# A change to a kernel

A Trainium2 kernel in Tile. Each change is traced through the code before it is run; then its result is given, and at the end why.

## The inputs

From the reference program:

~~~python
kernel_name = 'mk_gnn_preln_d4_gnn_r16_a962d7'
~~~

The reference program's inputs, by name, type and shape:

~~~text
x: float32 [6250, 128]
src: int32 [100000]
dst: int32 [100000]
edge_attr_3: float32 [100000, 3]
L0_gnn_W1: float32 [128, 128]
L0_gnn_b1: float32 [128]
L0_gnn_W2: float32 [128, 128]
L0_gnn_b2: float32 [128]
L2_gnn_W: float32 [128, 128]
L2_gnn_b: float32 [128]
L3_gnn_W1: float32 [131, 128]
L3_gnn_b1: float32 [128]
L3_gnn_W2: float32 [128, 128]
L3_gnn_b2: float32 [128]
L3_gnn_gamma: float32 [128]
L3_gnn_beta: float32 [128]
~~~

## The kernel

This version passes the check below. Parts that the changes do not touch are left out, as marked.

~~~python
from contextlib import ExitStack
import concourse.bass as bass
import concourse.tile as tile
from concourse import mybir
from concourse.masks import make_identity
F32 = mybir.dt.float32
F16 = mybir.dt.float16
I32 = mybir.dt.int32
AF = mybir.ActivationFunctionType
ALU = mybir.AluOpType
AX = mybir.AxisListType
PSUM = bass.MemoryType.PSUM
DRAM = bass.MemoryType.DRAM
P = 128
N = 6250
E = 100000
NC = 49
NP = NC * P
NT = 784
NTR = 782
GT = 16
NG = NT // GT
PAD = 48
GW = 224
CAPS = 8
DC = 16
SL = 32
LAG = 3
# ... lines 29 to 35 stand in the diff
EPS = 1e-5
LNMAX = 11.5
TSC = 1024.0
WN = 5
SB = 240
SBW = SB // WN
NW = N // WN
# ... lines 43 to 49 stand in the diff
AH = 7
ZG = 2 * LAG + 3
EXTRA = 0
PUMP = 1
class Gnn:
    def __init__(self, ctx, tc, io):
        self.ctx, self.tc, self.nc, self.io = ctx, tc, tc.nc, io
    def setup(self):
# ... lines 58 to 64 left out
        for k, sh in enumerate((0, 1, P)):
# ... lines 66 to 91 left out
        nc.vector.tensor_scalar(self.niotap, self.iotap, -1.0, None, op0=ALU.mult)
# ... lines 93 to 155 left out
        for _ in steps:
            pass
    def moments(self, x):
# ... lines 159 to 161 left out
        mv = nd.tile([P, 2], F32, name="mv")
# ... lines 163 to 167 left out
        rs = nd.tile([P, 1], F32, name="rs")
        nc.vector.reciprocal(rs, sd)
        return mv[:, 0:1], rs
    def layernorm(self, out, x):
        m, rs = yield from self.moments(x)
        self.nc.vector.tensor_scalar(out, x, m, rs, op0=ALU.subtract, op1=ALU.mult)
    def ln_relu(self, out, x, sc=1.0):
        m, rs = yield from self.moments(x)
# ... lines 176 to 180 left out
        self.nc.scalar.activation(out, x, AF.Relu, scale=rs, bias=b)
# ... lines 182 to 198 left out
    def pn(self, n=1):
        return self.psn.tile([P, 4 * P], F32, name="pn")[:, :n * P]
# ... lines 201 to 212 left out
    def degrees(self):
        nc, cp = self.nc, self.cp
        sd = cp.tile([P, NC], F32, name="dsq")
        nc.scalar.activation(sd, self.deg, AF.Sqrt, bias=self.ones[:, 0:1])
# ... lines 217 to 225 left out
        def times(name, t, k):
            o = cp.tile([P, NC], F32, name=name)
            nc.vector.tensor_scalar(o, t, k, None, op0=ALU.mult)
# ... lines 229 to 233 left out
    def pow2(self, name, w, b):
# ... lines 235 to 238 left out
        pw = self.pn()
        nc.tensor.matmul(pw, self.ones, aw, start=True, stop=True)
        nc.vector.scalar_tensor_tensor(ab, pw, LNMAX, ab, op0=ALU.mult, op1=ALU.add)
        m = self.nd.tile([P, 1], F32, name="sd")
        nc.vector.tensor_reduce(m, ab, axis=AX.X, op=ALU.max)
        nc.vector.tensor_scalar(m, m, 1e-30, 2.0 ** -15, op0=ALU.max, op1=ALU.mult)
        r = self.nd.tile([P, 1], F32, name="rs")
# ... lines 246 to 248 left out
        nc.vector.tensor_scalar(dn, up, -1.0, float(0x7F000000), op0=ALU.mult, op1=ALU.add)
# ... lines 250 to 253 left out
    def prep0_slow(self, c):
        v = self.nd.tile([P, P], F32, name="v")
        self.nc.vector.tensor_scalar(v, self.h[c], self.dinv[:, c:c + 1], None, op0=ALU.mult)
        self.store(0, c, v)
    def first_moments(self, dp, xa):
        nc = self.nc
        mv = dp.tile([P, NC, 2], F32, name="mva")
        for c in range(NC):
            st = self.nd.tile([P, 6], F32, name="st0", bufs=4)
            nc.vector.bn_stats(st, xa[:, c, :])
            nc.vector.bn_aggr(mv[:, c, :], st)
        return mv
    def prep0(self, dp, mv, xa, za):
        nc = self.nc
        rs, b = dp.tile([P, NC], F32, name="rsa"), dp.tile([P, NC], F32, name="ba")
        nc.scalar.activation(rs, mv[:, :, 1], AF.Sqrt, bias=self.eps)
        nc.vector.reciprocal(rs, rs)
        nc.vector.tensor_mul(rs, rs, self.d_up0)
# ... lines 272 to 278 stand in the diff
            else:
                nc.vector.tensor_scalar(v, xa[:, c, :], rs[:, c:c + 1], b[:, c:c + 1], op0=ALU.mult, op1=ALU.add)
                nc.scalar.activation(za[:, c, :P], v, AF.Relu)
                nc.vector.scalar_tensor_tensor(za[:, c, P:], v, 0.0, za[:, c, :P], op0=ALU.max, op1=ALU.subtract)
            if c % 7 == 6:
                a = c - 6
                nc.sync.dma_start(self.tabs[0][a * P:(a + 7) * P, :].rearrange("(c p) d -> p c d", p=P), za[:, a:a + 7, :])
    def fin_gcn1(self, c, aT):
        nc, nd = self.nc, self.nd
        pn = self.pn()
        nc.tensor.matmul(pn, aT, self.w01, start=True, stop=True)
        yield
        y = nd.tile([P, P], F32, name="y")
        nc.vector.scalar_tensor_tensor(y, pn, self.d_dn0[:, c:c + 1], self.b01, op0=ALU.mult, op1=ALU.add)
# ... lines 293 to 296 left out
    def fin_gcn2(self, c, aT):
        nc, nd = self.nc, self.nd
        x = self.load_x(0, c)
        pn = self.pn()
        nc.tensor.matmul(pn, aT, self.w02, start=True, stop=True)
        yield
        y = nd.tile([P, P], F32, name="y")
        nc.vector.scalar_tensor_tensor(y, pn, self.d_dn1[:, c:c + 1], self.b02, op0=ALU.mult, op1=ALU.add)
# ... lines 305 to 308 left out
        xc = nd.tile([P, P], F32, name="xc") if self.split else self.h[c]
        yield from self.capnorm(xc, h)
        self.store(2, c, xc)
        if self.split:
            yield
            pt = self.pn()
            nc.tensor.transpose(pt, xc, self.ident)
            ub = nd.tile([P, 2, P], F16, name="ub")
            nc.scalar.mul(ub[:, 0, :], xc, USC)
            yield
            xt = nd.tile([P, P], F32, name="s")
            nc.scalar.copy(xt, pt)
            nc.sync.dma_start(self.xt[c], xt)
            nc.vector.scalar_tensor_tensor(ub[:, 1, :], xc, USC, ub[:, 0, :], op0=ALU.mult, op1=ALU.subtract)
# ... lines 323 to 329 left out
    def fin_mean(self, c, aT):
        nc, nd = self.nc, self.nd
        x = self.load_x(2, c)
        pn = self.pn()
        nc.tensor.matmul(pn, aT, self.w2, start=True, stop=True)
# ... lines 335 to 349 left out
        pg = self.pn()
        nc.tensor.matmul(pg, hT, self.w31a, start=True, stop=True)
        yield
        gt = nd.tile([P, P], F32, name="v")
        if self.split:
            nc.vector.scalar_tensor_tensor(gt, pg, self.up3, self.b31u, op0=ALU.mult, op1=ALU.add)
            yield
            z = self.zg[:, c, :, :]
            nc.scalar.copy(z[:, 0, :], gt)
# ... lines 359 to 363 left out
    def fin_mlp(self, c, aT):
        nc, nd = self.nc, self.nd
        x = self.load_x(3, c)
        pn = self.pn()
        nc.tensor.matmul(pn, aT, self.w32, start=True, stop=True)
# ... lines 369 to 371 left out
        nc.vector.tensor_add(s, pn, h)
        y = nd.tile([P, P], F32, name="y")
        nc.vector.scalar_tensor_tensor(y, self.b32, self.deg[:, c:c + 1], s, op0=ALU.mult, op1=ALU.add)
# ... lines 375 to 381 left out
    def fast(self):
# ... lines 383 to 385 left out
        with tc.tile_pool(name="node", bufs=NDB) as self.nd, tc.tile_pool(name="zparts", bufs=1) as zp, ExitStack() as ctx:
            xa = zp.tile([P, NC, P], F32, name="xa")
            za = zp.tile([P, NC, 2 * P], F16, name="za")
            zb = [xa[:, c, :].bitcast(F16).rearrange("p (a b) -> p a b", a=2) for c in range(NC)]
            for k, a in enumerate(range(0, NC, 7)):
                (nc.sync if k % 2 else nc.scalar).dma_start(
                    xa[:, a:a + 7, :], self.io["x"][a * P:(a + 7) * P, :].rearrange("(c p) d -> p c d", p=P))
            wt = ctx.enter_context(tc.tile_pool(name="win", bufs=1))
            with tc.tile_pool(name="deg", bufs=1) as dp:
                self.count(dp)
                self.offsets(dp)
            self.sum_pools(ctx)
# ... lines 398 to 405 stand in the diff
            self.windows_and_sum()
            self.route_prep()
            self.mlp_prep()
            self.zp = zb
            self.fast_sum(1, DENSE[1], self.fin_gcn2)
        self.zput = None
        ctx0 = self.ctx.enter_context(ExitStack())
        if True:
            zp = ctx0.enter_context(tc.tile_pool(name="zrows", bufs=1))
            self.zt = zp.tile([P, ZG * GT * P], F32, name="zt")
# ... lines 416 to 421 left out
            with ExitStack() as ctx:
                self.nd = ctx.enter_context(tc.tile_pool(name="node", bufs=NDB))
# ... lines 424 to 426 left out
                self.zp = [za[:, c, :].rearrange("p (a b) -> p a b", a=2) for c in range(NC)]
                self.fast_sum(3, DENSE[2], self.fin_mean)
        self.nd = ctx0.enter_context(tc.tile_pool(name="node", bufs=NDB))
        self.fast_mlp()
        ctx0.close()
    def count(self, tmp):
        nc = self.nc
        HW, B = 14, 112
# ... lines 435 to 441 left out
        nc.gpsimd.iota(hb, pattern=[[8, NG], [0, GT]], base=-3, channel_multiplier=0)
# ... lines 443 to 447 left out
        HG = NG // 2 + 1
        W = 8 * HG + HW - 8
        self.cnt = tmp.tile([32, 2, 8 * NC + HW - 8], F16, name="cnt")
        with self.tc.tile_pool(name="psd", bufs=1, space=PSUM) as psd:
# ... lines 452 to 474 left out
    def offsets(self, dp):
# ... lines 476 to 481 left out
        pn = self.pn()
# ... lines 483 to 487 left out
        QW = NW // ST
# ... lines 489 to 507 left out
        before = dp.tile([ST, ST], F32, name="bef")
# ... lines 509 to 513 left out
        of = dp.tile([ST, QW], F32, name="of")
# ... lines 515 to 517 left out
    def window_edges(self, wt):
        QW = NW // ST
        run = wt.tile([ST, QW, P, 2], I32, name="run")
# ... lines 521 to 525 left out
    def window_columns(self, wp, wt, run):
        nc = self.nc
        QW = NW // ST
        self.wlo = wp.tile([P, NW], F16, name="wlo")
        self.wcc = wp.tile([P, NW], F16, name="wcc")
        self.wtab = wp.tile([P, NC * WN, WB], F16, name="wtab")
        nc.vector.tensor_copy(self.wtab, self.iota16[:, :NC * WN].unsqueeze(2).to_broadcast([P, NC * WN, WB]))
        wi = wt.tile([ST, QW], I32, name="wi")
        nc.gpsimd.iota(wi, pattern=[[WN, QW]], base=0, channel_multiplier=WN * QW)
        w5 = wt.tile([ST, QW], F32, name="w5")
        nc.vector.tensor_copy(w5, wi)
        H = 2
        for a in range(0, QW, H):
            ks = slice(a, a + H)
            li, lf, d = (wt.tile([ST, H, P], t, name=n, bufs=2) for n, t in (("wli", I32), ("wlf", F32), ("wd", F32)))
            to, fr = run[:, ks, :, 0], run[:, ks, :, 1]
            nc.vector.tensor_single_scalar(li, fr, P - 1, op=ALU.bitwise_and)
            nc.scalar.copy(lf, li)
            nc.vector.tensor_sub(d, to, w5[:, ks].unsqueeze(2).to_broadcast([ST, H, P]))
            nc.vector.tensor_scalar(to, d, WN - 0.5, 1000.0, op0=ALU.is_gt, op1=ALU.mult)
            nc.vector.tensor_add(d, d, to)
            nc.vector.tensor_single_scalar(fr, fr, 7, op=ALU.logical_shift_right)
            nc.vector.scalar_tensor_tensor(d, fr, float(WN), d, op0=ALU.mult, op1=ALU.add)
            for k in range(H):
                for v, o in ((d, self.wcc), (lf, self.wlo)):
                    pt = self.pn()
                    nc.tensor.transpose(pt[:, :ST], v[:, k, :], self.ident[:ST, :ST])
                    nc.scalar.copy(o.rearrange("p (q k) -> p q k", k=QW)[:, :, a + k], pt[:, :ST])
    def windows_and_sum(self):
        with self.tc.tile_pool(name="psw", bufs=2, space=PSUM) as self.psw, \
                self.tc.tile_pool(name="woh", bufs=3) as self.wop:
            self.fast_sum(0, DENSE[0], self.fin_gcn1, make=True)
    def count_block(self, a, b):
        nc = self.nc
        CW = NC * WN
        for j in range(0, SBW, WB):
# ... lines 562 to 568 left out
            for i in range(0, WB, 2):
# ... lines 570 to 574 left out
                nc.scalar.copy(dst, pw.rearrange("p i h d -> p h i d"))
# ... lines 576 to 582 left out
        oh = pool.tile([P, P], dt, name="oh")
# ... lines 584 to 587 left out
        pg = self.psg.tile([P, GW], F32, name="pg")
        self.nc.tensor.matmul(pg, self.zrow[:, :P], self.zrow[:, :GW], start=True, stop=False, skip_group_check=True)
        return pg
    def scatter(self, pg, j, msg, oh, last=False):
        o = 32 * (j // 4)
        self.nc.tensor.matmul(pg[:, o:o + P], msg, oh, start=False, stop=last, skip_group_check=True)
    def load_counts(self, b, i, end=None):
        for h in [end] if end else range(AH, NC + 1, AH):
            self.nc.sync.dma_start(self.ab[:, i, h - AH:h, :].rearrange("p h d -> p (h d)"), self.amat[b][:, (h - AH) * SB:h * SB])
    def sum_pools(self, ctx):
        tc = self.tc
        def pool(name, bufs, **kw):
            return ctx.enter_context(tc.tile_pool(name=name, bufs=bufs, **kw))
        self.rows_p, self.oh_p = pool("rows", ROWS), pool("oh", 8)
        self.psa, self.psg = pool("psa", 2, space=PSUM), pool("psg", 2, space=PSUM)
        self.acc = pool("acc", 1).tile([P, NP], F32, name="acc")
    def fast_sum(self, k, X, fin, make=False):
        nc, tc, acc = self.nc, self.tc, self.acc
        ab, rp, op, psa = self.ab, self.rows_p, self.oh_p, self.psa
        with ExitStack() as ctx2:
            ctx2.enter_context(tc.manual_schedule(engines={mybir.EngineType.Pool}))
            state, done, full, live = {"rest": X}, set(), set(), []
            def advance():
# ... lines 611 to 616 stand in the diff
                for f in list(live):
                    if next(f, live) is live:
                        live.remove(f)
            def own(ps, c, s, e):
                z = self.zp[c]
                if k == 3:
                    z = rp.tile([P, 2, P], F16, name="own", bufs=3)
                    nc.vector.tensor_scalar(z, self.zp[c], self.isz[:, c:c + 1], None, op0=ALU.mult)
                for i in range(2):
                    nc.tensor.matmul(ps, z[:, i, :], self.ident16[:, s:e], start=False, stop=(i == 1), skip_group_check=True)
            def dense(b, k2, later):
                a = ab[:, k2, :, :]
                if b * SB >= X:
                    return
                ps = psa.tile([P, SB], F32, name="ps")
                for h in range(NC):
                    for i in range(2):
                        nc.tensor.matmul(ps, self.zp[h][:, i, :], a[:, h, :], start=(h == 0 and i == 0), stop=False,
                                         skip_group_check=True)
                    if later is not None and h % AH == AH - 1:
# ... lines 637 to 640 left out
                while n < (b + 1) * SB:
# ... lines 642 to 645 left out
                nc.scalar.copy(acc[:, b * SB:(b + 1) * SB], ps)
                full.add(b)
            def gathered():
                upto = X
                for g in range(max(0, (X - 177) // P), NG):
                    if P * g + 176 <= X:
                        continue
                    pg = self.open_group()
                    for j in range(GT):
                        t = g * GT + j
                        if t >= NTR or 32 * (t // 4) + 80 <= X:
                            continue
                        r = rp.tile([P, 2, P], F16, name="r")
# ... lines 659 to 670 left out
                    upto = e
# ... lines 672 to 698 left out
            for n, b in enumerate(order):
                nxt, later = iter(()), None
                if make:
                    nxt = counts(n + 1)
# ... lines 703 to 722 left out
            while live:
                pump()
    def mlp_prep(self):
        nc, dr = self.nc, self.dr
        BF = mybir.dt.bfloat16
        self.up3, self.dn3 = self.pow2("3", self.w31a, self.b31)
        self.b31u = self.cp.tile([P, P], F32, name="b31u")
        nc.vector.tensor_scalar(self.b31u, self.b31, self.up3, None, op0=ALU.mult)
        self.at3 = dr.tile([3, 3, NT * P], BF, name="at3")
        w3 = dr.tile([3, 3, P], BF, name="w3")
        def parts(pool, v, shape, put):
            for i in range(3):
                h = pool.tile(shape, BF, name="pb")
                nc.scalar.copy(h, v)
# ... lines 737 to 739 left out
        with self.tc.tile_pool(name="parts", bufs=2) as pool:
            w = pool.tile([3, P], F32, name="wf")
            nc.vector.tensor_scalar(w, self.w31b, self.up3[:3, :], None, op0=ALU.mult)
            parts(pool, w, [3, P], lambda i, h: nc.sync.dma_start(w3[i], h))
            Q = NT // 4
            for a in range(0, NT, Q):
# ... lines 746 to 749 left out
                parts(pool, v, [P, 3, Q], lambda i, h: nc.sync.dma_start(row(self.at3[i]), h))
# ... lines 751 to 753 left out
    def fast_mlp(self):
        nc, tc = self.nc, self.tc
        BF, I16 = mybir.dt.bfloat16, mybir.dt.int16
        with ExitStack() as ctx:
            def pool(name, bufs, **kw):
                return ctx.enter_context(tc.tile_pool(name=name, bufs=bufs, **kw))
            one, rp = pool("mlp1", 1), pool("rows", 3)
            pse, psd = pool("pse", 2, space=PSUM), pool("psd", 1, space=PSUM)
            psl, psr = pool("psl", 2, space=PSUM), pool("psr", 1, space=PSUM)
            ring = psr.tile([P, 3 * P], F32, name="ring")
            zero = self.zrow[:, :P]
            for k in range(3):
                nc.tensor.matmul(ring[:, k * P:k * P + P], zero, zero, start=(k == 0), stop=False, skip_group_check=True)
# ... lines 767 to 773 stand in the diff
            def load(g):
                G = Group()
                G.g = g
                G.at = rp.tile([27, GT * P], BF, name="at")
                s = self.at3[:, :, g * GT * P:(g + 1) * GT * P]
                for i in range(3):
# ... lines 780 to 786 stand in the diff
                    si = rp.tile([P, P], I32, name="si")
                    nc.sync.dma_start(si, flat[:, t * P:(t + 1) * P].to_broadcast([P, P]))
                    key = rp.tile([P, P], I16, name="key")
                    nc.vector.tensor_scalar(key, si, self.iotap, None, op0=ALU.subtract)
                    k = (ND * (g % 2) + n) * NC * P // 2
                    m = G.mask[j] = self.zt[:, k:k + NC * P // 2].bitcast(F16).rearrange("p (h e) -> p h e", h=NC)
# ... lines 793 to 795 left out
                return G
            def attributes(G, pe, js):
                for i, j in enumerate(js):
                    nc.tensor.matmul(pe[:, i, :], G.at[:, j * P:(j + 1) * P], self.w27, start=True, stop=True)
            def dense(G):
                if not G.dense:
                    return
                pd = psd.tile([P, ND, P], F32, name="pd")
                for i, j in enumerate(G.dense):
                    nc.tensor.matmul(pd[:, i, :], G.at[:, j * P:(j + 1) * P], self.w27, start=True, stop=False)
                    for h in range(NC):
                        for k in range(2):
                            nc.tensor.matmul(pd[:, i, :], G.mask[j][:, h, :], self.zg[:, h, k, :], start=False,
# ... lines 809 to 811 left out
                n = len(G.dense)
                G.dm = rp.tile([P, ND, P], F32, name="dm", bufs=2)
                nc.scalar.activation(G.dm[:, :n, :], pd[:, :n, :], AF.Gelu, scale=self.dn3)
            def slots(G, js, m):
                for i, j in enumerate(js):
                    self.to_slots(G.pl, j, m[:, i, :], G.ow[0])
            def close(G):
                g = G.g
                for j in range(GT):
                    if g * GT + j >= NTR:
                        i = j % 4 * SL
                        nc.tensor.matmul(G.pl[i:i + SL, j // 4, :], self.zrow[:, :SL], self.zrow[:, :P], start=True, stop=True,
                                         skip_group_check=True)
                sl = rp.tile([P, GT // 4, P], F32, name="sl", bufs=2)
                nc.scalar.copy(sl, G.pl)
                for h in range(2):
                    self.from_slots(ring, g, sl, G.ow[1], h)
                for c in [g - 1] * (g > 0) + [g] * (g == NG - 1):
                    r = ring[:, c % 3 * P:c % 3 * P + P]
                    a = rp.tile([P, P], F32, name="ac")
                    nc.scalar.copy(a, r)
                    if c + 3 < NC:
                        nc.scalar.copy(r, zero)
                    self.fin_mlp(c, a)
            G = load(0)
            for _ in dense(G):
                pass
            late = []
            for g in range(NG):
                nxt = load(g + 1) if g + 1 < NG else None
# ... lines 842 to 849 stand in the diff
                    n = len(js)
                    for i, j in enumerate(js):
                        self.gather(r[:, i, :], self.tab[4], g * GT + j)
                    s = rp.tile([P, 4, P], F32, name="s4")
                    nc.vector.tensor_add(s[:, :n, :], r[:, :n, :], pe[:, :n, :])
                    m = rp.tile([P, 4, P], F32, name="m4")
                    nc.scalar.activation(m[:, :n, :], s[:, :n, :], AF.Gelu, scale=self.dn3)
                    for _ in range(4):
                        next(work, None)
                    for f in late:
                        f()
                    late = [lambda G=G, js=js, m=m: slots(G, js, m)]
                late.append(lambda G=G: close(G))
                for _ in work:
                    pass
                G = nxt
            for f in late:
                f()
    def slot_rows(self, pool, g, k):
        v, n = ((self.rel, GT), (self.slot, GT // 4))[k]
        w = (SL, P)[k]
        o = pool.tile([P, n, w], F32, name=f"os{k}")
        self.nc.vector.tensor_tensor(o, v[:, g * n:(g + 1) * n].unsqueeze(2).to_broadcast([P, n, w]),
                                     self.iota[:, :w].unsqueeze(1).to_broadcast([P, n, w]), op=ALU.is_equal)
        return o
# ... lines 875 to 877 left out
    def from_slots(self, ring, g, sl, ow, h):
        nc = self.nc
        for q in (2 * h, 2 * h + 1):
            o = P * g - PAD + 32 * q
            a, e = max(o, 0), min(o + P, NP)
            while a < e:
# ... lines 884 to 888 left out
    def route_prep(self):
# ... lines 890 to 894 left out
        self.slot = self.cp.tile([P, NT // 4], F32, name="slot")
        for a in range(0, NT, P):
            n = min(P, NT - a)
            pn = self.pn()
            nc.tensor.matmul(pn[:, :n], first, self.dl[:, a:a + n], start=True, stop=True)
            nc.vector.tensor_sub(self.rel[:, a:a + n], self.dl[:, a:a + n], pn[:, :n])
            for i in range(P // SL):
                ps = slice(SL * i, SL * (i + 1))
                nc.vector.tensor_scalar(self.slot[ps, a // 4:(a + n) // 4],
                                        pn[ps, :n].rearrange("p (q i) -> p q i", i=4)[:, :, i],
                                        self.iotap[ps, :], float(-SL * i), op0=ALU.add, op1=ALU.add)
        dloc = self.dr.tile([P, NT], F16, name="dloc")
        with self.tc.tile_pool(name="flat", bufs=1) as fp:
# ... lines 908 to 913 left out
            nc.vector.tensor_scalar(ff, fb, -32.0, float(PAD), op0=ALU.mult, op1=ALU.add)
# ... lines 915 to 926 left out
    def fast_route(self):
# ... lines 928 to 930 left out
        with ExitStack() as ctx:
            zp = ctx.enter_context(tc.tile_pool(name="z", bufs=2 * LAG + 2))
            rp = ctx.enter_context(tc.tile_pool(name="ro", bufs=2))
            pse = ctx.enter_context(tc.tile_pool(name="pse", bufs=2, space=PSUM))
            psl = ctx.enter_context(tc.tile_pool(name="psl", bufs=1, space=PSUM))
            psr = ctx.enter_context(tc.tile_pool(name="psr", bufs=1, space=PSUM))
            rings = [psr.tile([P, 3 * P], F32, name=f"ring{s}") for s in range(3)]
            zero = self.zrow[:, :P]
            for c in range(3):
                x = rp.tile([P, P], F32, name="xc", bufs=4)
                nc.sync.dma_start(x, self.xt[c])
# ... lines 942 to 948 stand in the diff
                    if j == 0:
                        k = (g - NG) % ZG * GT * P
                        zs[g] = self.zt[:, k:k + GT * P].rearrange("p (j d) -> p j d", j=GT)
                    self.gather(zs[g][:, j, :], self.tab[2], t)
                    yield
            loads, fed = load(), [0]
            def feed(upto):
                while fed[0] < upto:
                    next(loads, None)
                    fed[0] += 1
            def rows_load(g):
                o = g * GT * P
                db = rp.tile([P, GT * P], F16, name="db", bufs=1)
                nc.sync.dma_start(db, dflat[:, o:o + GT * P].to_broadcast([P, GT * P]))
                ohs[g] = db
            def rows(g):
                ot = zp.tile([P, GT * P], F16, name="ot")
                db = ohs[g]
                ohs[g] = ot
                for a in range(0, GT * P, 4 * P):
                    o = ot[:, a:a + 4 * P]
                    nc.scalar.activation(o, db[:, a:a + 4 * P], AF.Abs, bias=self.niotap)
                    nc.scalar.activation(o, o, AF.Relu, scale=-1.0, bias=self.ones[:, 0:1])
                    yield
                if g + 1 < NG:
                    rows_load(g + 1)
            def slot_rows(g, k):
                made = slots.setdefault(g, [None, None])
                if made[k] is None:
                    made[k] = self.slot_rows(zp, g, k)
            class Item:
                def __init__(self, s, g):
                    self.s, self.g = s, g
            def own_load(it):
                if it.g + 2 < NC:
                    it.xc = rp.tile([P, P], F32, name="xc", bufs=4)
                    nc.sync.dma_start(it.xc, self.xt[it.g + 2])
            def u_load(it):
                it.uw = rp.tile([P, GT // 4, 2, P], F16, name="uw")
                for q in range(GT // 4):
                    r0 = P * it.g + 32 * q
                    nc.sync.dma_start(it.uw[:, q, :, :].rearrange("p a b -> p (a b)"), uts[it.s][r0:r0 + P, :])
                it.pe, it.ms = {}, {}
                own_load(it)
            def u_rows(it, q):
                pe = it.pe[q] = pse.tile([P, 4, P], F32, name="pe")
                for i in range(4):
                    j = q * 4 + i
                    for k in range(2):
                        nc.tensor.matmul(pe[:, i, :], ohs[it.g][:, j * P:(j + 1) * P], it.uw[:, q, k, :],
                                         start=(k == 0), stop=(k == 1))
            def product(it, q):
                if q == 0:
                    it.pr = rp.tile([P, DC, PT * CAPS], F32, name="pr")
                if q * 4 < PT:
                    n = 4 * CAPS
                    o = it.pr[:, :, q * n:q * n + n].rearrange("p d n -> p n d")
                else:
                    if q * 4 == PT:
                        it.pd = rp.tile([P, (GT - PT) * CAPS, DC], F32, name="pd")
                    o = it.pd[:, (q * 4 - PT) * CAPS:(q * 4 - PT + 4) * CAPS, :]
                nc.vector.tensor_mul(o, zs[it.g][:, q * 4:q * 4 + 4, :].rearrange("p j (c d) -> p (j c) d", d=DC),
                                     it.pe[q].rearrange("p j (c d) -> p (j c) d", d=DC))
            def logits_pe(it, h):
                if h == 0:
                    it.lp = self.pn()[:, :PT * CAPS]
                for d in range(DC // 2 * h, DC // 2 * (h + 1)):
                    nc.tensor.matmul(it.lp, self.ident, it.pr[:, d, :], start=(d == 0), stop=(d == DC - 1))
            def exponentials(it):
                it.ex = rp.tile([P, GT, CAPS], F32, name="ex")
                ex = it.ex.rearrange("p j c -> p (j c)")
                nc.scalar.activation(ex[:, :PT * CAPS], it.lp, AF.Exp, scale=1.0 / USC)
            def logits_rest(it):
                it.lg = rp.tile([P, (GT - PT) * CAPS], F32, name="lg")
                nc.vector.tensor_reduce(it.lg, it.pd, axis=AX.X, op=ALU.add)
            def exponentials_rest(it):
                ex = it.ex.rearrange("p j c -> p (j c)")
                nc.scalar.activation(ex[:, PT * CAPS:], it.lg, AF.Exp, scale=1.0 / USC)
            def softmax_a(it):
                it.sm = rp.tile([P, GT], F32, name="sm")
                nc.vector.tensor_reduce(it.sm, it.ex, axis=AX.X, op=ALU.add)
            def softmax_b(it):
                nc.vector.reciprocal(it.sm, it.sm)
            def softmax_c(it):
                it.pw = rp.tile([P, GT, CAPS], F32, name="pw")
                nc.vector.tensor_mul(it.pw, it.ex, it.sm.unsqueeze(2).to_broadcast([P, GT, CAPS]))
            def messages(it, q, on_pool):
                at = it.g + it.s * LAG
                pool = POOLT[0 if at < 2 * LAG else 1 if at < NG else 2][q]
                z, pw, k = zs[it.g], it.pw, q * 8
                if q not in it.ms:
                    it.ms[q] = rp.tile([P, 8, P], F32, name="ms")
                e, a, b = (nc.gpsimd, 8 - pool, 8) if on_pool else (nc.vector, 0, 8 - pool)
                if a < b:
                    e.tensor_mul(it.ms[q][:, a:b, :].rearrange("p j (c d) -> p (j c) d", d=DC),
                                 z[:, k + a:k + b, :].rearrange("p j (c d) -> p (j c) d", d=DC),
                                 pw[:, k + a:k + b, :].rearrange("p j c -> p (j c)").unsqueeze(2)
                                 .to_broadcast([P, (b - a) * CAPS, DC]))
            def scatter(it, q):
                if q == 0:
                    it.pl = psl.tile([P, GT // 4, P], F32, name="pl")
                for i in range(8):
                    self.to_slots(it.pl, q * 8 + i, it.ms[q][:, i, :], slots[it.g][0])
            def slots_out(it):
                it.sl = rp.tile([P, GT // 4, P], F32, name="sl", bufs=1)
                nc.scalar.copy(it.sl, it.pl)
            def collect(it, h):
                g, ring = it.g, rings[it.s]
                self.from_slots(ring, g, it.sl, slots[g][1], h)
                if it.s == 2 and h:
                    del zs[g], ohs[g], slots[g]
                    done[0] = g
            def chunks(it):
                return [it.g - 1] * (it.g > 0) + [it.g] * (it.g == NG - 1)
            class Fin:
                pass
            def fin_a(it, c):
                f = Fin()
                f.s, f.c = it.s, c
                if f.s == 2:
                    f.x = rp.tile([P, P], F32, name="x", bufs=3)
                    nc.sync.dma_start(f.x, self.xd[1][c * P:(c + 1) * P, :])
                r = rings[it.s][:, c % 3 * P:c % 3 * P + P]
# ... lines 1072 to 1081 stand in the diff
                nc.tensor.matmul(f.pn[:, P:P + CAPS], f.sq, self.capsel, start=True, stop=True)
            def fin_b(f):
                sc = USC if f.s < 2 else 1.0
                f.nr = rp.tile([P, CAPS], F32, name="nr")
                nc.scalar.activation(f.nr, f.pn[:, P:P + CAPS], AF.Sqrt, scale=1.0 / sc ** 2)
            def fin_c(f):
                sc = USC if f.s < 2 else 1.0
                f.rn = rp.tile([P, CAPS], F32, name="rn")
                nc.vector.tensor_scalar(f.rn, f.nr, 1e-12 / sc, None, op0=ALU.max)
            def fin_c2(f):
                nc.vector.reciprocal(f.rn, f.rn)
            def fin_c3(f):
# ... lines 1094 to 1099 stand in the diff
            def fin_d(f):
                c = f.c
                if f.s < 2:
                    nc.vector.tensor_sub(f.b[:, 1, :], f.u, f.b[:, 0, :])
                    nc.sync.dma_start(uts[f.s + 1][PAD + c * P:PAD + (c + 1) * P, :], f.b.rearrange("p a b -> p (a b)"))
                    made.add((f.s, c))
                else:
                    nc.vector.tensor_add(f.x, f.x, f.u)
                    nc.sync.dma_start(self.xd[2][c * P:(c + 1) * P, :], f.x)
                    st = rp.tile([P, 6], F32, name="st")
                    nc.vector.bn_stats(st, f.x)
                    f.mv = rp.tile([P, 2], F32, name="mv", bufs=4)
                    nc.vector.bn_aggr(f.mv, st)
            def fin_e(f):
                f.sd = rp.tile([P, 1], F32, name="sd")
                nc.scalar.activation(f.sd, f.mv[:, 1:2], AF.Sqrt, bias=self.epst, scale=TSC ** -2)
            def fin_f(f):
# ... lines 1117 to 1127 stand in the diff
            def ready(it):
                return it.s == 0 or (it.s - 1, min(it.g + 1, NC - 1)) in made
            items = [Item(s, step - s * LAG) for step in range(NG) for s in range(3) if step >= s * LAG]
            items += [Item(s, g) for s in (1, 2) for g in range(NG - s * LAG, NG)]
            order = {"P": eng.Pool, "V": eng.DVE, "A": eng.Activation, "T": eng.PE, "S": eng.SP}
            ctx.enter_context(tc.manual_schedule(engines={order[e] for e in ORDER}))
            rows_load(0)
# ... lines 1135 to 1234 stand in the diff
                tc.tile_pool(name="sps", bufs=2, space=PSUM) as ps:
            agg = self.dr.tile([NP + P, P], F32, name="agg")
            utab = self.dr.tile([NP, P], F32, name="utab")
            zero = s1.tile([P, P], F32, name="szero")
            nc.vector.memset(zero, 0.0)
            ti = s1.tile([P, 1], I32, name="sti")
            nc.gpsimd.iota(ti, pattern=[[1, 1]], base=TRASH, channel_multiplier=1)
            trash = s1.tile([P, 1], F32, name="strash")
            nc.vector.tensor_copy(trash, ti)
            low = s1.tile([ST, ST], F32, name="slow")
# ... lines 1245 to 1247 left out
            def edges(make):
                nc.sync.dma_start(agg.rearrange("(k p) d -> p k d", p=P),
                                  zero.unsqueeze(1).to_broadcast([P, NC + 1, P]))
                with tc.For_i(0, E // ST, 1) as t:
# ... lines 1252 to 1262 left out
                    same = sp.tile([ST, ST], F32, name="same")
# ... lines 1264 to 1268 left out
                    before = sp.tile([ST, ST], F32, name="before")
                    nc.vector.tensor_mul(before, same, low)
                    cnt = sp.tile([ST, 1], F32, name="cnt")
                    nc.vector.tensor_reduce(cnt, before, axis=AX.X, op=ALU.add)
# ... lines 1273 to 1361 left out
    def build(self):
# ... lines 1363 to 1366 left out
        with tc.tile_pool(name="tmp", bufs=1) as self.tmp:
# ... lines 1368 to 1373 left out
        with br.Else():
            self.split = False
            with tc.tile_pool(name="node", bufs=2) as self.nd:
# ... lines 1377 to 1380 left out
def layout(np, inputs):
    L = NT * P
# ... lines 1383 to 1409 left out
def kernel(**inputs):
# ... lines 1411 to 1415 left out
    io = {k[3:]: nc.dram_tensor(k, v.shape, mybir.dt.from_np(v.dtype), kind="ExternalInput").ap()
          for k, v in arrays.items()}
    io["out"] = nc.dram_tensor("out_0", (NP, P), F32, kind="ExternalOutput").ap()
# ... lines 1419 to 1422 left out
~~~

## The check

Each version is built for the chip and then run in the instruction-level simulator with its race detector on. The run must end, and the outputs must be finite and agree with the reference within bounds. A version can fail by a data race, a semaphore race, a deadlock, NaN or inf, wrong values, a read of memory that it has not written, or a refusal by the build. The simulator fills memory that was never written with NaN and refuses most reads of bytes that still belong to an earlier tile. Tile gives a tile its slot at its first write; tiles of one tag take their slots in the order in which the code first writes them, while other ready work may be reordered; a deadlock over slots is found when the kernel is built.

## Change 1, to the kernel above

~~~diff
--- before.py
+++ after.py
@@ -29,7 +29,10 @@
 USC = 256.0
 ORDER = "PVTAS"
 PT = 12
-SLOT = 'W1 C0 s0 l G3 s1 C1 p0 a s2 G1 p1 u2 m0 p2 M0 e u3 t b M1 S0 R0 p3 m1 c0 f0 c1 f1 w R1 r c2 x S1 X W0 v0 g G0 o d v1 w'
+ALL = 'C0 C1 a y t b c0 c1 c2 h d e f0 f1 f2 g s0 s1 s2 m0 M0 m1 M1 S0 S1 o l p0 u2 p1 u3 p2 v0 p3 v1 R0 R1 x r X'
+SLOTS = ('C0 s0 l G3 s1 C1 p0 a y s2 G1 p1 u2 m0 p2 M0 u3 t b M1 S0 R0 p3 m1 c0 c1 w R1 r c2 h x S1 X v0 G0 o d v1 w',
+         'C0 s0 l G3 s1 C1 p0 a y s2 G1 p1 u2 m0 p2 M0 u3 t b M1 S0 R0 p3 m1 c0 c1 w R1 r c2 h x S1 X v0 G0 o d v1 w',
+         'W1 C0 s0 l G3 s1 C1 p0 a y s2 G1 p1 u2 m0 p2 M0 e u3 t b M1 S0 R0 p3 m1 c0 f0 c1 f1 f2 w R1 r c2 h x S1 X W0 v0 g G0 o d v1 w')
 POOLT = ((0, 0), (3, 4), (5, 5))
 ST = 125
 TRASH = NP
@@ -43,7 +46,7 @@
 WB = 4
 MLPD = (7, 15)
 LEAD = 0
-ROWS = 14
+ROWS = 12
 DENSE = (4320, 4320, 4320)
 XA = max(DENSE)
 NDB = 4
@@ -272,7 +275,7 @@
         nc.vector.scalar_tensor_tensor(b, mv[:, :, 0], -1.0, rs, op0=ALU.mult, op1=ALU.mult)
         for c in range(NC):
             v = self.nd.tile([P, P], F32, name="x", bufs=6)
-            if c % 2:
+            if c % 3 == 2:
                 for o in (v, za[:, c, :P]):
                     nc.scalar.activation(o, xa[:, c, :], AF.Relu, scale=rs[:, c:c + 1], bias=b[:, c:c + 1])
                 nc.vector.tensor_sub(za[:, c, P:], v, za[:, c, :P])
@@ -398,8 +401,8 @@
             run = self.window_edges(wt)
             self.degrees()
             mv = self.first_moments(wt, xa)
+            self.window_columns(zp, wt, run)
             self.prep0(wt, mv, xa, za)
-            self.window_columns(zp, wt, run)
             za = [za[:, c, :].rearrange("p (a b) -> p a b", a=2) for c in range(NC)]
             self.ab, self.blocks = ctx.enter_context(tc.tile_pool(name="amat", bufs=1)).tile([P, 2, NC, SB], F16, name="a"), [None, None]
             self.zp, self.zput = za, zb
@@ -611,6 +614,8 @@
                 for c in range(NC):
                     s, e = c * P, (c + 1) * P
                     if c not in done and all(b in full for b in range(s // SB, -(-min(e, X) // SB))) and (e <= X or e <= state["rest"]):
+                        while len(live) >= NDB:
+                            pump()
                         live.append(fin(c, acc[:, s:e]))
                         done.add(c)
             def pump():
@@ -767,7 +772,6 @@
             first = one.tile([P, NC, P], I16, name="first")
             nc.gpsimd.iota(first, pattern=[[P, NC], [0, P]], base=0, channel_multiplier=0)
             flat = self.io["srcE"].rearrange("a b -> (a b)").unsqueeze(0)
-            sets = [[j for j in range(GT) if j not in MLPD][a:a + 4] for a in range(0, GT - len(MLPD), 4)]
             ND = len(MLPD)
             class Group:
                 pass
@@ -780,7 +784,7 @@
                     for j in range(3):
                         nc.sync.dma_start(G.at[9 * i + 3 * j:9 * i + 3 * j + 3, :], s[i])
                 G.ow = [self.slot_rows(rp, g, k) for k in range(2)]
-                G.dense = [j for j in MLPD if g * GT + j < NTR]
+                G.dense = [j for j in MLPD if g and g * GT + j < NTR]
                 G.mask = {}
                 for n, j in enumerate(G.dense):
                     t = g * GT + j
@@ -842,8 +846,8 @@
                 work = dense(nxt) if nxt else iter(())
                 G.pl = psl.tile([P, GT // 4, P], F32, name="pl")
                 slots(G, G.dense, G.dm) if G.dense else None
-                for js in sets:
-                    js = [j for j in js if g * GT + j < NTR]
+                others = [j for j in range(GT) if j not in G.dense and g * GT + j < NTR]
+                for js in [others[a:a + 4] for a in range(0, len(others), 4)]:
                     r = rp.tile([P, 4, P], F32, name="r4", bufs=4)
                     pe = pse.tile([P, 4, P], F32, name="pe")
                     attributes(G, pe, js)
@@ -942,7 +946,7 @@
                 for r in rings:
                     nc.tensor.matmul(r[:, c * P:c * P + P], zero, zero, start=(c == 0), stop=False, skip_group_check=True)
                     nc.scalar.copy(r[:, c * P:c * P + P], x)
-            zs, ohs, slots, made = {}, {}, {}, set()
+            zs, ohs, slots, made, done = {}, {}, {}, set(), [0]
             def load():
                 for t in range(NT):
                     g, j = divmod(t, GT)
@@ -1072,10 +1076,11 @@
                 a, sq = rp.tile([P, P], F32, name="ac"), rp.tile([P, P], F32, name="aq", bufs=1)
                 nc.scalar.copy(a, r)
                 nc.scalar.activation(sq, r, AF.Square)
-                if c + 3 < NC:
-                    nc.scalar.copy(r, it.xc)
                 f.a, f.sq = a, sq
                 return f
+            def fin_y(it, f):
+                if f.c + 3 < NC:
+                    nc.scalar.copy(rings[f.s][:, f.c % 3 * P:f.c % 3 * P + P], it.xc)
             def fin_t(f, pn):
                 f.pn = pn
                 nc.tensor.transpose(f.pn[:, :P], f.a, self.ident)
@@ -1094,6 +1099,7 @@
                 f.u = rp.tile([P, P], F32, name="us")
                 nc.vector.tensor_mul(f.u.rearrange("p (c d) -> p c d", d=DC), f.pn[:, :P].rearrange("p (c d) -> p c d", d=DC),
                                      f.rn.unsqueeze(2).to_broadcast([P, CAPS, DC]))
+            def fin_h(f):
                 if f.s < 2:
                     f.b = rp.tile([P, 2, P], F16, name="ub")
                     nc.scalar.copy(f.b[:, 0, :], f.u)
@@ -1117,11 +1123,12 @@
                 f.rs = rp.tile([P, 1], F32, name="rs")
                 nc.vector.reciprocal(f.rs, f.sd)
             def fin_f2(f):
-                rs, b = f.rs, rp.tile([P, 1], F32, name="lb")
-                nc.vector.scalar_tensor_tensor(b, f.mv[:, 0:1], -1.0, rs, op0=ALU.mult, op1=ALU.mult)
+                f.nb = rp.tile([P, 1], F32, name="lb")
+                nc.vector.scalar_tensor_tensor(f.nb, f.mv[:, 0:1], -1.0, f.rs, op0=ALU.mult, op1=ALU.mult)
+            def fin_f3(f):
                 f.h, f.z = rp.tile([P, P], F32, name="hr"), rp.tile([P, 2, P], F16, name="ub")
                 for o in (f.h, f.z[:, 0, :]):
-                    nc.scalar.activation(o, f.x, AF.Relu, scale=rs, bias=b)
+                    nc.scalar.activation(o, f.x, AF.Relu, scale=f.rs, bias=f.nb)
             def fin_g(f):
                 nc.vector.tensor_sub(f.z[:, 1, :], f.h, f.z[:, 0, :])
                 nc.sync.dma_start(self.tabs[3][f.c * P:(f.c + 1) * P, :], f.z.rearrange("p a b -> p (a b)"))
@@ -1135,100 +1142,116 @@
             made_rows = rows(0)
             for _ in made_rows:
                 pass
-            slot_rows(0, 0)
-            slot_rows(0, 1)
             u_load(items[0])
             u_rows(items[0], 0)
             u_rows(items[0], 1)
             feed(GT)
-            done, parts = [0], list(range(AH, NC + 1, AH))
-            I, J, K, L, n, upto = items[0], None, None, [], 0, GT
-            while I or J or K or L:
+            parts = list(range(AH, NC + 1, AH))
+            class Slot:
+                def __init__(self, n, I, J, K, L, kind):
+                    self.n, self.I, self.J, self.K, self.L, self.kind = n, I, J, K, L, kind
+                    self.nxt = items[n + 1] if n + 1 < len(items) else None
+                    self.fins, self.did, self.loaded = [], set(), False
+            def run(S, op):
+                o, k = op[0], int(op[1:] or 0)
+                I, J, K, nxt = S.I, S.J, S.K, S.nxt
+                if o == "w":
+                    next(made_rows, None)
+                    return
+                if o == "G":
+                    feed(S.upto - k)
+                    return
+                if op in S.did:
+                    return
+                S.did.add(op)
+                if o == "C" and K:
+                    if k == 0:
+                        slot_rows(K.g, 1)
+                    collect(K, k)
+                elif o == "l" and nxt and ready(nxt):
+                    u_load(nxt)
+                    S.loaded = True
+                elif o == "p" and I:
+                    product(I, k)
+                elif o == "u" and I:
+                    u_rows(I, k)
+                elif o == "v" and nxt:
+                    if nxt.s == 0:
+                        for _ in made_rows:
+                            pass
+                    if S.loaded:
+                        u_rows(nxt, k)
+                elif o == "a" and K:
+                    S.fins = [fin_a(K, c) for c in chunks(K)]
+                elif o == "y":
+                    for f in S.fins:
+                        fin_y(K, f)
+                elif o == "t" and S.fins:
+                    pn = self.pn(4)
+                    for i, f in enumerate(S.fins):
+                        fin_t(f, pn[:, 2 * P * i:])
+                elif o == "s" and J:
+                    (softmax_a, softmax_b, softmax_c)[k](J)
+                elif o in "mM" and J:
+                    messages(J, k, o == "M")
+                elif o == "S" and J:
+                    if k == 0:
+                        slot_rows(J.g, 0)
+                    scatter(J, k)
+                elif o == "R" and I:
+                    logits_pe(I, k)
+                elif o == "x" and I:
+                    exponentials(I)
+                elif o == "r" and I:
+                    logits_rest(I)
+                elif o == "X" and I:
+                    exponentials_rest(I)
+                elif o == "o" and J:
+                    slots_out(J)
+                elif o == "W" and nxt and nxt.s == 0:
+                    slot_rows(nxt.g, k)
+                elif o in "bchd":
+                    for f in S.fins:
+                        {"b": (fin_b,), "c": (fin_c, fin_c2, fin_c3), "h": (fin_h,), "d": (fin_d,)}[o][k](f)
+                elif o in "efg":
+                    for f in S.L:
+                        {"e": (fin_e,), "f": (fin_f, fin_f2, fin_f3), "g": (fin_g,)}[o][k](f)
+            def rest(S):
+                if S:
+                    for op in ALL.split():
+                        run(S, op)
+            prev, S = None, Slot(0, items[0], None, None, [], 0)
+            while True:
+                I = S.I
                 if I:
                     upto = GT * (I.g + I.s * LAG + 1) + GT * (I.s + 2) / 3
-                nxt = items[n + 1] if n + 1 < len(items) else None
-                early = nxt and ready(nxt)
+                S.upto = upto
                 if I and I.s == 0 and I.g + 1 < NG:
                     made_rows = rows(I.g + 1)
-                fins = []
-                for op in SLOT.split():
-                    o, k = op[0], int(op[1:] or 0)
-                    if o == "C" and K:
-                        collect(K, k)
-                    elif o == "l" and early:
-                        u_load(nxt)
-                    elif o == "p" and I:
-                        product(I, k)
-                    elif o == "u" and I:
-                        u_rows(I, k)
-                    elif o == "v" and nxt:
-                        if nxt.s == 0:
-                            for _ in made_rows:
-                                pass
-                        if early:
-                            u_rows(nxt, k)
-                    elif o == "a" and K:
-                        fins = [fin_a(K, c) for c in chunks(K)]
-                    elif o == "t" and fins:
-                        pn = self.pn(4)
-                        for i, f in enumerate(fins):
-                            fin_t(f, pn[:, 2 * P * i:])
-                    elif o == "b":
-                        for f in fins:
-                            fin_b(f)
-                    elif o == "e":
-                        for f in L:
-                            fin_e(f)
-                    elif o == "s" and J:
-                        (softmax_a, softmax_b, softmax_c)[k](J)
-                    elif o in "mM" and J:
-                        messages(J, k, o == "M")
-                    elif o == "S" and J:
-                        scatter(J, k)
-                    elif o == "R" and I:
-                        logits_pe(I, k)
-                    elif o == "x" and I:
-                        exponentials(I)
-                    elif o == "r" and I:
-                        logits_rest(I)
-                    elif o == "X" and I:
-                        exponentials_rest(I)
-                    elif o == "c":
-                        for f in fins:
-                            (fin_c, fin_c2, fin_c3)[k](f)
-                    elif o == "d":
-                        for f in fins:
-                            fin_d(f)
-                    elif o == "f":
-                        for f in L:
-                            (fin_f, fin_f2)[k](f)
-                    elif o == "g":
-                        for f in L:
-                            fin_g(f)
-                    elif o == "o" and J:
-                        slots_out(J)
-                    elif o == "w":
-                        next(made_rows, None)
-                    elif o == "W" and nxt and nxt.s == 0:
-                        slot_rows(nxt.g, k)
-                    elif o == "G":
-                        feed(upto - k)
-                if nxt and not early:
+                if prev and (prev.kind + 1) % 3 != S.kind:
+                    rest(prev)
+                for op in SLOTS[S.kind].split():
+                    if op[-1] != "'":
+                        run(S, op)
+                    elif prev:
+                        run(prev, op[:-1])
+                rest(prev)
+                nxt = S.nxt
+                if nxt and not S.loaded:
                     if ready(nxt):
                         u_load(nxt)
                         u_rows(nxt, 0)
                         u_rows(nxt, 1)
                     else:
                         nxt = None
-                if nxt or n + 1 >= len(items):
-                    n += 1
-                    if nxt and nxt.s == 0:
-                        slot_rows(nxt.g, 0)
-                        slot_rows(nxt.g, 1)
-                L = [f for f in fins if f.s == 2]
-                if K and parts and done[0] >= NG - ZG + 2:
+                n = S.n + 1 if nxt or not S.nxt else S.n
+                if S.K and parts and done[0] >= NG - ZG + 2:
                     self.load_counts(0, 0, parts.pop(0))
-                I, J, K = nxt, I, J
+                L = [f for f in S.fins if f.s == 2]
+                if not (nxt or S.I or S.J or L):
+                    rest(S)
+                    break
+                prev, S = S, Slot(n, nxt, S.I, S.J, L, nxt.s if nxt else S.kind)
     def slow(self):
         nc, tc = self.nc, self.tc
         with tc.tile_pool(name="sl", bufs=2) as sp, tc.tile_pool(name="sl1", bufs=1) as s1, \
~~~

### Trace

1. The hunks, in order.
- `SLOT` becomes `ALL` plus three `SLOTS` lists (two identical without `e`, `f*`, `g`, `W*`). New ops are `y`, `h` and `f2`.
- `ROWS` goes 14 to 12: pool `rows` has two fewer buffers.
- `prep0`: the ACT branch is taken for `c % 3 == 2`, not for odd `c`. Tiles `v` and `za`.
- `window_columns` moves before `prep0`. Pools `zp`, `wt` and PSUM `pn`.
- `advance` pumps while `len(live) >= NDB`.
- `fast_mlp`: group 0 has no dense tiles, and the other tiles are regrouped. Tiles `pl`, `dm`, `r4`, `pe`.
- `done` is defined earlier.
- `fin_a` loses the ring refill, which becomes `fin_y`. PSUM `ring`, tile `xc`.
- `fin_c3` splits off `fin_h` (tag `ub`). `fin_f2` splits off `fin_f3` (tags `lb`, `hr`, `ub`).
- The slot loop becomes `Slot`, `run` and `rest`. One-hot tags `os0` and `os1` may now be made lazily.

2. `window_columns` early. It reads `run`, `self.iota16` and `self.ident`, and writes `wlo`, `wcc`, `wtab` and `wt` temporaries. `prep0` reads `mv`, `xa` and `self.d_up0` (printed as used after `degrees()`). Neither reads the other's output, and pools and tags are the same set, so totals do not grow. Closed.

3. `prep0` with `c % 3 == 2`. For c=0 and 1, DVE makes the affine `v`, ACT makes `za = relu(v)`, and DVE makes `max(v,0) - za`. For c=2, ACT makes `v` and `za` already rectified and DVE subtracts. Both give hi/lo of the same value. 49 chunks are covered either way and the DMA at `c % 7 == 6` follows all seven. Closed.

4. `advance`: can `while len(live) >= NDB: pump()` spin for ever? `pump` does `next(f, live)` on every live generator and removes finished ones. The printed `fin_*` generators are finite with a few yields, so length falls below 4. `pump` is a later name in the same function, bound before `advance` is called. Work is only emitted earlier, and its input `acc[:, s:e]` was already complete by the `full` and `state["rest"]` tests. Closed.

5. `ROWS = 12`. Tile `r` has 12 buffers, against `oh` with 8. The deciding lookahead lines (659–698) are left out, so whether code holds more than 12 rows cannot be read. Nothing printed ties a lookahead to 14.

6. `fast_mlp`. For g=0, `G.dense = []`, so `dense(G)` returns at once, `slots(G, G.dense, G.dm) if G.dense` skips the unset `dm`, and `others` is 0..15 in four sets of 4. For g=20, dense is 7 and 15, and 14 others give 4,4,4,2. For g=48, 768+j<782 means j<14; dense is [7], 13 others give 4,4,4,1, and `close` zeroes j=14,15. All sixteen quadrants of `pl` are written in each case. At most four tiles occur in a set, fitting `[P, 4, P]`. Closed.

7. Ring refill. For a single chunk ACT runs `copy(a, r)`, square, then `fin_y`'s copy, with `a y` adjacent in all lists: the same ACT order as before. c=g-1, c+3=g+2, and `own_load` loads `xt[g+2]` under `g + 2 < NC`, the same bound as `f.c + 3 < NC`. For g=48 there are two fins with c+3≥50, so `it.xc` is never touched. The next `C0` into that ring comes in a later slot. The Skill's PSUM page says ACT writes leave the written-bits alone, so later accumulation adds onto the refill. Closed.

8. `xc` has 4 buffers. At `l` the holders are nxt, I, J and K (K frees at `y`, after `l`): four. Fits.

9. Are any ops lost? Kinds 0 and 1 lack `e f0 f1 f2 g`. In steady state (step t) slot I=(1,t-3) has K.s=2, so `L` reaches the kind-2 slot, which lists `e … f0 … f1 f2 … g`. In the tail, I=(1,47) has K=(2,42), so `L` falls in slot (1,48), kind 1, unlisted. The next slot is kind 2, and (1+1)%3 equals 2, so `rest(prev)` runs after it and does `e f g` from `ALL`. The held `f.x` (bufs 3) and `f.mv` (bufs 4) are not pressed there, since that slot's K=(1,47). Complete.

10. Start and stall. Items 0–3 are s=0, g=0..3; item 4 is (1,0). In slot I=(0,3), K=(0,1) makes only (0,0), and `ready` needs (0,1), so nxt becomes None and n stays 3. The stalled slot has J=(0,3), K=(0,2) and makes (0,1) at `d`; `ready` then holds, `u_load` and `u_rows` run at the end. `v0` was guarded by `S.loaded`. `S.did` blocks repeats in `rest`. Correct.

11. The lazy one-hots. `C0` does `slot_rows(K.g, 1)` and `S0` does `slot_rows(J.g, 0)` before their readers, so each is written first. Is there a slot shortage in `zp` (8 buffers)? At slot I=(2,0), `W1` makes os1 for g=7 before `C0` makes it for g=6: allocated 0..5, 7, 6, which is eight. Then g=8 at slot (2,1) needs a release, and g=0's last `C1` was in slot (1,4), earlier. Later, g=14 at slot (2,7) needs g=6 freed, done at slot (1,10); g=7 is still live. Slots come from a free pool, so the swapped order only swaps addresses. Eight live suffices.

12. `ub`, 2 buffers. Worst case is slot (2,42): `f2` takes one for (2,41)'s `f.z`, and `h` takes two for K=(0,48). The third ACT copy waits for `g`'s DVE subtraction and DMA. Between `h` and `g` in the list (`x S1 X W0 v0`), DVE gets nothing that waits on the blocked ACT (`W0` is off, since nxt is s=1). `g` therefore proceeds, and frees a buffer. For `aq` with bufs 1, the second square waits for the PE matmul at `t`. PE work before it (`u2`, `u3`) waits on DVE products only, none of which needs later ACT work. No cycle.

13. `fin_h` and `fin_f3`. `f.b` is written at `h` before `d` reads it; `f.nb` is written at `f1` before `f2`. All lists and `ALL` keep `c2 h d` and `f0 f1 f2 g`. Operands are the former ones, legal for ACT and DVE.

14. The end. Slot (2,48), then J only with K=(2,47), then K=(2,48) with two fins, then an `L`-only slot running `e..g`; then nothing remains, `rest(S)`, break. `x`: two new plus one from `L` is three of three. `made_rows` is read as an enclosing name, and `v` drains it before a new s=0 item. Every Python name resolves.

15. Weighing. No certain fault stands. The riskiest new access is os1 made out of order at slot (2,0), closed by the release at `C1` with `del zs[g], ohs[g], slots[g]` and eight buffers. What remains open is the unseen row lookahead against 12 buffers. The forecast is a pass.

Verdict before the run: it passes the check (chance of passing: 82 in 100).

### Result

The version passed the check.

## Why change 1 passed

A near version deadlocked:

~~~text
DeadlockException: Deadlock detected!
Tile oh_37186 (needed by I-37187, InstTensorScalarPtr from kernel.py::587) is waiting for a slot of tag 'oh' (without tag= or offset=, a tile's tag is its name) of pool 'oh' (bufs=8); all of that tag's slots are held by oh_37062, oh_37070, oh_37087, oh_37103, oh_37120, oh_37136, oh_37153, oh_37170.
Tile x_36917 (needed by I-36918, InstDMACopy from kernel.py::1075) is waiting for a slot of tag 'x' (without tag= or offset=, a tile's tag is its name) of pool 'ro' (bufs=3); all of that tag's slots are held by x_36741, x_36856, x_36911.
[cut]
~~~

From that version to this one:

~~~diff
--- before.py
+++ after.py
@@ -773,5 +773,4 @@
             nc.gpsimd.iota(first, pattern=[[P, NC], [0, P]], base=0, channel_multiplier=0)
             flat = self.io["srcE"].rearrange("a b -> (a b)").unsqueeze(0)
-            sets = [[j for j in range(GT) if j not in MLPD][a:a + 4] for a in range(0, GT - len(MLPD), 4)]
             ND = len(MLPD)
             class Group:
@@ -786,5 +785,5 @@
                         nc.sync.dma_start(G.at[9 * i + 3 * j:9 * i + 3 * j + 3, :], s[i])
                 G.ow = [self.slot_rows(rp, g, k) for k in range(2)]
-                G.dense = [j for j in MLPD if g * GT + j < NTR]
+                G.dense = [j for j in MLPD if g and g * GT + j < NTR]
                 G.mask = {}
                 for n, j in enumerate(G.dense):
@@ -848,6 +847,6 @@
                 G.pl = psl.tile([P, GT // 4, P], F32, name="pl")
                 slots(G, G.dense, G.dm) if G.dense else None
-                for js in sets:
-                    js = [j for j in js if g * GT + j < NTR]
+                others = [j for j in range(GT) if j not in G.dense and g * GT + j < NTR]
+                for js in [others[a:a + 4] for a in range(0, len(others), 4)]:
                     r = rp.tile([P, 4, P], F32, name="r4", bufs=4)
                     pe = pse.tile([P, 4, P], F32, name="pe")
@@ -1253,5 +1252,5 @@
                     rest(S)
                     break
-                prev, S = S, Slot(n, nxt, S.I, S.J, L, nxt.s if nxt else (S.kind + 1) % 3)
+                prev, S = S, Slot(n, nxt, S.I, S.J, L, nxt.s if nxt else S.kind)
     def slow(self):
         nc, tc = self.nc, self.tc
~~~

The tightest place is tag `x` of `ro` (`bufs=3`) in the tail. In the slot after (2,48), `L` holds chunk 45 and `a` loads chunk 46. In the next slot K is (2,48), and `chunks` gives 47 and 48, two loads at once. Chunk 45 must be released by then, which needs its `f2`, the last reader of `f.x`.

`nxt.s if nxt else S.kind` ensures this: both tail slots keep kind 2, whose list runs `e`, `f0`, `f1`, `f2`, `g`. Chunk 45 is released in its own slot, so 46, 47 and 48 fill three of three.

The near version computed `(S.kind + 1) % 3`, so those slots had kinds 0 and 1, whose lists lack those ops. Also `(prev.kind + 1) % 3 != S.kind` was false, so `rest(prev)` came only after the second slot's own list. Its `a` then needed a fourth `x` while 45, 46 and 47 were held and 45's release stood later in the order that `tc.manual_schedule` pins.

The message fits: `x_36917` waits behind `x_36741`, `x_36856` and `x_36911`. Matching ids to chunks is inference; the `oh` wait is likely downstream. The deciding rule, first-write slots with too few buffers and the release standing behind the waiting work in the order that `tc.manual_schedule` pins, comes from the check's text, code and message.

On a chip. No chip run of this version is shown, and a pass in the simulator leaves that open.

The trace in hindsight. The forecast was right. Step 14 decided it: "two new plus one from `L` is three of three" recounts correctly as chunks 47, 48 and 46. It did not name `nxt.s if nxt else S.kind`, the choice that keeps the count at three. Step 9 worked out the `rest` rule for (1,48) but did not carry it to the empty-`nxt` slots, and step 10 followed the stall without the kind. Step 15 placed the main risk at os1, though the near run failed at `x`.

Step 13 is too wide where it says that all lists keep `f0 f1 f2 g`: only the kind-2 list and `ALL` hold those ops, as steps 1 and 9 say. Step 5 rested on left-out lines; the pass settles its doubt about `ROWS = 12` and the slot counts of steps 8, 11 and 12.

To carry over. When a software pipeline picks its op list by slot kind, follow the drain slots with no next item: check which list each gets, when leftovers run, and count live tiles where the last item makes two chunks.
